# A change to a kernel

A Trainium2 kernel in Tile for eight cores. Each change is traced through the code before it is run; then its result is given, and at the end why.

## The inputs

From the reference program:

~~~python
kernel_name = 'mk_macaron_d1_jaxref_r4_8deaf8'
~~~

The reference program's inputs, by name, type and shape, before any split over the cores:

~~~text
L0_attn_h: bfloat16 [2, 2048, 256]
L0_attn_down_w: bfloat16 [64, 256]
L0_attn_up_w: bfloat16 [256, 64]
L0_attn_conv_w: bfloat16 [3, 64, 4]
L0_attn_conv_b: bfloat16 [3, 64]
L0_attn_Wr_w: bfloat16 [3, 64, 64]
L0_attn_Wr_b: bfloat16 [3, 64]
L0_attn_Wi_w: bfloat16 [3, 64, 64]
L0_attn_Wi_b: bfloat16 [3, 64]
L0_attn_log_a: bfloat16 [3, 64]
L0_attn_out_w: bfloat16 [3, 64, 64]
L0_attn_norm_w: bfloat16 [3, 64]
L0_ffn_Wr: bfloat16 [256, 8]
L0_ffn_br: bfloat16 [8]
L0_ffn_ln_g: bfloat16 [256]
L0_ffn_ln_b: bfloat16 [256]
L0_ffn_W1: bfloat16 [8, 256, 1024]
L0_ffn_b1: bfloat16 [8, 1024]
L0_ffn_W2: bfloat16 [8, 1024, 256]
L0_ffn_b2: bfloat16 [8, 256]
~~~

## The kernel

This version passes the check below.

~~~python
from concourse import mybir
import concourse.bass as bass
from concourse.libnrt import PhysicalAddress, get_dma_mask_from_physical, logical_to_physical_core_id
NOSYNC = mybir.DependencyInfo(mybir.DependencyClass.NoSync, mybir.DependencyReason.DATA)
BF = mybir.dt.bfloat16
F16 = mybir.dt.float16
F32 = mybir.dt.float32
I32 = mybir.dt.int32
A = mybir.AluOpType
AF = mybir.ActivationFunctionType
AX = mybir.AxisListType
ET = mybir.EngineType
G8 = [list(range(8))]
NE, NL, CH, D, F, T = 8, 3, 64, 256, 1024, 512
def input_shard_spec():
    return {"L0_attn_h": (None, ("core_a", "core_b", "hbm"), None)}
def bc(ap, axis, n):
    u = ap.unsqueeze(axis)
    s = list(u.shape)
    s[axis] = n
    return u.to_broadcast(s)
def kernel(tc, ins, outs):
    nc = tc.nc
    out = outs[0]
    h_in = ins["L0_attn_h"]
    V, S, P, PE = nc.vector, nc.scalar, nc.gpsimd, nc.tensor
    I = {k.replace("L0_", ""): v[:] for k, v in ins.items()}
    import contextlib
    with contextlib.ExitStack() as stk:
        cp = stk.enter_context(tc.sbuf_pool(name="cp", bufs=1))
        wk = stk.enter_context(tc.sbuf_pool(name="wk", bufs=2))
        psz = stk.enter_context(tc.psum_pool(name="psz", bufs=3))
        psy = stk.enter_context(tc.psum_pool(name="psy", bufs=2))
        psm = stk.enter_context(tc.psum_pool(name="psm", bufs=2))
        psd = stk.enter_context(tc.psum_pool(name="psd", bufs=1))
        def ct(shape, dt, name):
            return cp.tile(shape, dt, name=name)
        S.preload_act_table_set("natural_log_exp_and_others")
        pid = nc.vector.partition_id()
        ld = nc.sync.dma_start
        x_in = ct([128, 4, D], BF, "x_in")
        ld(out=x_in[:], in_=h_in.rearrange("b (c p) d -> p (b c) d", p=128))
        wr_sb = ct([128, 2, NE], BF, "wr_sb")
        ld(out=wr_sb[:], in_=I["ffn_Wr"].rearrange("(k p) e -> p k e", p=128))
        br_sb = ct([128, NE], BF, "br_sb")
        ld(out=br_sb[:], in_=I["ffn_br"].partition_broadcast(128))
        vec = ct([84, 128], BF, "vec")
        w1 = [ct([128, 2, F], BF, f"w1_{e}") for e in range(NE)]
        w2 = [ct([128, 8, D], BF, f"w2_{e}") for e in range(NE)]
        dwn = ct([CH, D], BF, "dwn")
        upn = ct([128, 2, 2, CH], BF, "upn")
        bdn = ct([128, 3, NL, 128], BF, "bdn")
        cw = ct([128, NL, 4], BF, "cw")
        avn = ct([15, 2, CH], BF, "avn")
        small = [
            (vec[0:64, :], I["ffn_b1"].rearrange("e (t p) -> (e t) p", p=128)),
            (vec[64:80, :], I["ffn_b2"].rearrange("e (t p) -> (e t) p", p=128)),
            (vec[80:82, :], I["ffn_ln_g"].rearrange("(t p) -> t p", p=128)),
            (vec[82:84, :], I["ffn_ln_b"].rearrange("(t p) -> t p", p=128)),
            (dwn[:], I["attn_down_w"]),
        ]
        for j in range(2):
            small.append((upn[:, :, j, :], I["attn_up_w"].rearrange("(k p) c -> p k c", p=128)))
            for q, nm in enumerate(("attn_Wr_w", "attn_Wi_w", "attn_out_w")):
                small.append((bdn[64 * j:64 * j + 64, q, :, 64 * j:64 * j + 64], I[nm].rearrange("l o i -> o l i")))
            small.append((cw[64 * j:64 * j + 64], I["attn_conv_w"].rearrange("l c k -> c l k")))
            for q, nm in enumerate(("attn_conv_b", "attn_Wr_b", "attn_Wi_b", "attn_log_a", "attn_norm_w")):
                small.append((avn[3 * q:3 * q + 3, j, :], I[nm]))
        def ld_small(n):
            for _ in range(min(n, len(small))):
                o, i = small.pop(0)
                ld(out=o, in_=i)
        ident = ct([128, 128], BF, "ident")
        P.memset(ident[:], 0.0)
        P.affine_select(out=ident[:], in_=ident[:], compare_op=A.not_equal, fill=1.0, base=0,
                        pattern=[[-1, 128]], channel_multiplier=1)
        ones = ct([128, 128], BF, "ones")
        P.memset(ones[:], 1.0)
        P.memset(bdn[:], 0.0)
        for e in range(NE):
            ld(out=w1[e][:], in_=I["ffn_W1"][e].rearrange("(k p) f -> p k f", p=128))
            ld_small(2)
            ld(out=w2[e][:], in_=I["ffn_W2"][e].rearrange("(k p) d -> p k d", p=128))
            ld_small(2)
        assert not small
        identh = ct([128, 128], F16, "identh")
        P.tensor_copy(identh[:], ident[:])
        tri = ct([128, 128], BF, "tri")
        P.memset(tri[:], 0.0)
        P.affine_select(out=tri[:], in_=tri[:], compare_op=A.is_ge, fill=1.0, base=0,
                        pattern=[[-1, 128]], channel_multiplier=1)
        onesbd = ct([128, 128], BF, "onesbd")
        P.memset(onesbd[:], 0.0)
        P.memset(onesbd[0:64, 0:64], 1.0 / 64)
        P.memset(onesbd[64:128, 64:128], 1.0 / 64)
        iot_i = ct([128, T], I32, "iot_i")
        P.iota(iot_i[:], [[1, T]], base=0, channel_multiplier=0)
        iot = ct([128, T], F16, "iot")
        P.tensor_copy(iot[:], iot_i[:])
        pio_i = ct([128, 4], I32, "pio_i")
        P.iota(pio_i[:], [[128, 4]], base=0, channel_multiplier=1)
        pio = ct([128, 4], F32, "pio")
        P.tensor_copy(pio[:], pio_i[:])
        io8_i = ct([128, NE], I32, "io8_i")
        P.iota(io8_i[:], [[-1, NE]], base=8, channel_multiplier=0)
        io8 = ct([128, NE], F32, "io8")
        P.tensor_copy(io8[:], io8_i[:])
        zer = ct([128, 256], F32, "zer")
        P.memset(zer[:], 0.0)
        g0 = ct([128, 9, 3], BF, "g0")
        P.memset(g0[:, 0, :], 0.0)
        gs = [ct([128, 9, 6], F32, f"g{l}") for l in range(NL)]
        Sxs = [ct([128, 10], F32, f"Sx{l}") for l in range(NL)]
        for l in range(NL):
            P.memset(gs[l][:, 0, :], 0.0)
            P.memset(Sxs[l][:, 0:2], 0.0)
        xsT = ct([128, 2, 1024], BF, "f_xsT")
        P.memset(xsT[:, :, 512:], 0.0)
        ysT = ct([128, 2, 1024], BF, "f_ysT")
        yws = [ct([128, 2, 512], BF, f"f_yw{j}") for j in range(2)]
        for j in range(2):
            P.memset(yws[j][:], 0.0)
        ev = [ct([128, 8, D], BF, f"ev{c}") for c in range(4)]
        def transposes(dst_ps, srcs):
            for o, i in srcs:
                n = i.shape[0]
                PE.transpose(dst_ps[o], i, ident[:n, :n])
        csum_ps = psm.tile([128, 512], F32, name="m")
        for k in range(2):
            PE.matmul(csum_ps[:, :NE], ones[:], wr_sb[:, k, :], start=(k == 0), stop=(k == 1))
        csum = ct([128, NE], F32, "csum")
        V.tensor_copy(csum[:], csum_ps[:, :NE])
        vt_ps = psm.tile([128, 1024], BF, name="m")
        PE.transpose(vt_ps[:, :84], vec[:], ident[:84, :84])
        vT = ct([128, 84], F32, "vT")
        V.tensor_copy(vT[:], vt_ps[:, :84])
        b1c = lambda e, t: vT[:, e * 8 + t:e * 8 + t + 1]
        b2c = lambda e, t: vT[:, 64 + e * 2 + t:64 + e * 2 + t + 1]
        gc = lambda t: vT[:, 80 + t:81 + t]
        bcl = lambda t: vT[:, 82 + t:83 + t]
        def attn_prep(gate):
            dwT = ct([128, 2, CH], BF, "dwT")
            ps = psm.tile([128, 1024], BF, name="m")
            for k in range(2):
                tc.add_manual_dep(PE.transpose(ps[:, k * CH:k * CH + CH], dwn[:, k * 128:k * 128 + 128], ident[:CH, :CH]).ins,
                                  gate, NOSYNC, reason="after the early experts")
            V.tensor_copy(dwT[:], ps[:, :128].rearrange("p (k c) -> p k c", k=2))
            upT = ct([128, D], BF, "upT")
            ps = psm.tile([128, 1024], BF, name="m")
            for k in range(2):
                tc.add_manual_dep(PE.transpose(ps[:, k * 128:k * 128 + 128], upn[:, k].rearrange("p j c -> p (j c)"), ident[:]).ins,
                                  gate, NOSYNC, reason="after the early experts")
            V.tensor_copy(upT[:], ps[:, :D])
            WT = ct([128, 3, NL, 128], BF, "WT")
            for q in range(3):
                ps = psm.tile([128, 1024], BF, name="m")
                for l in range(NL):
                    tc.add_manual_dep(PE.transpose(ps[:, l * 128:l * 128 + 128], bdn[:, q, l, :], ident[:]).ins,
                                      gate, NOSYNC, reason="after the early experts")
                V.tensor_copy(WT[:, q], ps[:, :NL * 128].rearrange("p (l c) -> p l c", l=NL))
            ps = psm.tile([128, 1024], BF, name="m")
            tc.add_manual_dep(PE.transpose(ps[:, :15], avn[:].rearrange("r j c -> r (j c)"), ident[:15, :15]).ins,
                              gate, NOSYNC, reason="after the early experts")
            av = ct([128, 15], F32, "av")
            V.tensor_copy(av[:], ps[:, :15])
            cb_bf = ct([128, NL], BF, "cb_bf")
            V.tensor_copy(cb_bf[:], av[:, 0:3])
            fw = ct([128, 3, NL, 4, 128], BF, "fw")
            for l in range(NL):
                for q in range(2):
                    P.tensor_tensor(fw[:, q, l], bc(WT[:, q, l, :], 1, 4), bc(cw[:, l, :], 2, 128), op=A.mult)
                P.tensor_tensor(fw[:, 2, l], bc(ident[:], 1, 4), bc(cw[:, l, :], 2, 128), op=A.mult)
            ps = psm.tile([128, 512], F32, name="m")
            for l in range(NL):
                for q in range(2):
                    PE.matmul(ps[:, l * 2 + q:l * 2 + q + 1], WT[:, q, l, :], cb_bf[:, l:l + 1], start=True, stop=True)
            nb = ct([128, NL, 2], F32, "nb")
            V.tensor_tensor(nb[:], ps[:, :6].rearrange("p (l q) -> p l q", q=2),
                            av[:, 3:9].rearrange("p (q l) -> p l q", q=2), op=A.add)
            V.tensor_scalar(nb[:], nb[:], -1.0, None, op0=A.mult)
            la = av[:, 9:12]
            t = [ct([128, NL], F32, f"ls{i}") for i in range(6)]
            V.tensor_scalar(t[0][:], la, -1.0, None, op0=A.mult)
            V.tensor_tensor(t[0][:], t[0][:], la, op=A.min)
            S.activation(t[1][:], t[0][:], AF.Exp)
            V.tensor_scalar(t[2][:], t[1][:], 1.0, None, op0=A.add)
            S.activation(t[3][:], t[2][:], AF.Ln)
            V.tensor_scalar(t[2][:], t[2][:], -1.0, 1e-30, op0=A.add, op1=A.add)
            V.reciprocal(t[2][:], t[2][:])
            V.tensor_scalar(t[3][:], t[3][:], 1e-30, None, op0=A.add)
            V.tensor_tensor(t[3][:], t[3][:], t[2][:], op=A.mult)
            V.tensor_tensor(t[3][:], t[3][:], t[1][:], op=A.mult)
            V.tensor_scalar(t[4][:], la, 0.0, None, op0=A.min)
            V.tensor_tensor(t[4][:], t[4][:], t[3][:], op=A.subtract)
            V.tensor_scalar(t[5][:], t[4][:], -8.0, 1e-19, op0=A.mult, op1=A.max)
            S.activation(t[5][:], t[5][:], AF.Ln)
            uw_ps = psm.tile([128, 512], F32, name="m")
            for k in range(2):
                PE.matmul(uw_ps[:, :NE], upn[:, k].rearrange("p j c -> p (j c)"), wr_sb[:, k, :], start=(k == 0), stop=(k == 1))
            for k in range(2):
                PE.matmul(uw_ps[:, NE:NE + 1], upn[:, k].rearrange("p j c -> p (j c)"), ones[:, 0:1], start=(k == 0), stop=(k == 1))
            usum = ct([128, 1], F32, "usum")
            V.tensor_scalar(usum[:], uw_ps[:, NE:NE + 1], 1.0 / D, None, op0=A.mult)
            UW = ct([128, NE + 1], BF, "UW")
            ucs = ct([128, NE], F32, "ucs")
            V.tensor_scalar(ucs[:], csum[:], usum[:, 0:1], None, op0=A.mult)
            V.tensor_tensor(UW[:, :NE], uw_ps[:, :NE], ucs[:], op=A.subtract)
            V.tensor_copy(UW[:, NE:], usum[:])
            return dict(dwT=dwT, upT=upT, WT=WT, fw=fw, nb=nb, lca=t[5], cb=av[:, 0:3], nw=av[:, 12:15], UW=UW)
        def ln_stats(x, nm):
            st = ct([128, 4, 6], F32, nm + "st")
            mv = ct([128, 4, 2], F32, nm + "mv")
            for c in range(4):
                V.bn_stats(st[:, c, :], x[:, c, :])
            for c in range(4):
                V.bn_aggr(mv[:, c, :], st[:, c, :])
            return mv
        def rstd_of(var, nm, scale, bias, pw=-0.5):
            r = ct([128, 4], F32, nm)
            S.activation(r[:], var, AF.Ln, bias=bias, scale=scale)
            S.activation(r[:], r[:], AF.Exp, scale=pw)
            return r
        reg_reason = "token counts and their prefix sums, at most 512 by construction"
        def ffn(n, lt_, xn, r2, x, outs_, mid_cb, final_cb):
            nm = f"f{n}_"
            mx = ct([128, 4], F32, nm + "mx")
            V.tensor_reduce(mx[:], lt_[:], axis=AX.X, op=A.max)
            key = ct([128, 4, NE], F32, nm + "key")
            V.tensor_tensor(key[:], lt_[:], bc(mx[:], 2, NE), op=A.is_ge)
            V.tensor_tensor(key[:], key[:], bc(io8[:], 1, 4), op=A.mult)
            km = ct([128, 4], F32, nm + "km")
            V.tensor_reduce(km[:], key[:], axis=AX.X, op=A.max)
            ol = ct([128, 4, 2, NE], BF, nm + "ol")
            V.tensor_tensor(ol[:, :, 0, :], key[:], bc(km[:], 2, NE), op=A.is_equal)
            V.tensor_tensor(ol[:, :, 1, :], bc(km[:], 2, NE), bc(io8[:], 1, 4), op=A.is_gt)
            cn_ps = psm.tile([128, 2 * NE], F32, name="m")
            for c in range(4):
                PE.matmul(cn_ps[:], ones[:], ol[:, c].rearrange("p a e -> p (a e)"), start=(c == 0), stop=(c == 3))
            ii = ct([1, 2 * NE], I32, nm + "ii")
            V.tensor_scalar(ii[:, :NE], cn_ps[0:1, :NE], 1.0, None, op0=A.max)
            V.tensor_copy(ii[:, NE:], cn_ps[0:1, NE:])
            pos_ps = psm.tile([128, 4, NE], F32, name="m")
            PE.matmul(pos_ps[:], tri[:], ol[:, :, 0, :], start=True, stop=False)
            for s in range(1, 4):
                PE.matmul(pos_ps[:, s:, :], ones[:], ol[:, :4 - s, 0, :], start=False, stop=False)
            for c in range(4):
                PE.matmul(pos_ps[:], ones[:], bc(ol[:, c, 1, :], 1, 4), start=False, stop=(c == 3))
            pm = ct([128, 4, NE], F32, nm + "pm")
            V.tensor_tensor(pm[:], pos_ps[:], ol[:, :, 0, :], op=A.mult)
            slot = ct([128, 4], F32, nm + "slot")
            V.tensor_reduce(slot[:], pm[:], axis=AX.X, op=A.add)
            Pm = ct([128, 4, T], BF, "f_P")
            for c in range(4):
                lastP = V.tensor_scalar(Pm[:, c, :], iot[:], slot[:, c:c + 1], r2[:, c:c + 1], op0=A.is_equal, op1=A.mult)
            for k in range(2):
                ds_ps = psz.tile([128, 512], F32, name="z")
                for c in range(4):
                    PE.matmul(ds_ps[:], xn[:, c, k * 128:k * 128 + 128], Pm[:, c, :], start=(c == 0), stop=(c == 3))
                V.tensor_scalar(xsT[:, k, :256], ds_ps[:, :256], gc(k), bcl(k), op0=A.mult, op1=A.add)
                S.activation(xsT[:, k, 256:512], ds_ps[:, 256:], AF.Identity, bias=bcl(k), scale=gc(k))
            slh = ct([128, 4], F16, nm + "slh")
            V.tensor_copy(slh[:], slot[:])
            sb_ps = psm.tile([128, 512], F32, name="m")
            for c in range(4):
                PE.matmul(sb_ps[:, c * 128:c * 128 + 128], slh[:, c:c + 1].to_broadcast([128, 128]), identh[:], start=True, stop=True)
            sb = ct([128, T], F16, "f_sb")
            S.activation(sb[:], sb_ps[:], AF.Copy)
            PT = ct([128, 4, T], BF, "f_PT")
            for st in range(4):
                P.tensor_scalar(PT[:, st, :], sb[:], pio[:, st:st + 1], None, op0=A.is_equal)
            ge = ct([128, 4, NE], F32, nm + "ge")
            V.tensor_tensor(ge[:], lt_[:], bc(mx[:], 2, NE), op=A.subtract)
            S.activation(ge[:], ge[:], AF.Exp)
            gt = ct([128, 4], F32, nm + "gt")
            V.tensor_reduce(gt[:], ge[:], axis=AX.X, op=A.add)
            V.reciprocal(gt[:], gt[:])
            V.tensor_scalar(gt[:], gt[:], 0.5, None, op0=A.mult)
            engs = {ET.PE: PE, ET.Activation: S, ET.DVE: V}
            vals = {}
            for et, eng in engs.items():
                li, vv = nc.values_load_multi_w_load_instructions(
                    ii[0:1, :], engines=[et], min_val=0, max_val=512,
                    skip_runtime_bounds_check_because=reg_reason)
                vals[et] = vv
                if et == ET.DVE:
                    for q in li:
                        tc.add_manual_dep(getattr(q, "ins", q), lastP.ins.name, NOSYNC, reason="P first")
            hts = {}
            def shp(et, e):
                r = engs[et].shape_register(n * NE + e)
                return r
            OFF = lambda e: bass.ds(vals[ET.DVE][NE + e], 512)
            def up(e):
                for et, eng in engs.items():
                    eng.move_shape([shp(et, e)], [[(1, vals[et][e])]])
                hT = wk.tile([128, 8, 512], BF, name="hT")
                hts[e] = hT
                if e == 0:
                    xs = xsT[:, :, :512]
                else:
                    xs = wk.tile([128, 2, 512], BF, name="xs")
                    V.tensor_copy(xs[:], xsT[:, :, OFF(e)])
                for t in range(8):
                    z = psz.tile([128, 512], F32, name="z")
                    for k in range(2):
                        mm = PE.matmul(z[:].shape_from_register(shp(ET.PE, e)), w1[e][:, k, t * 128:t * 128 + 128],
                                       xs[:, k, :].shape_from_register(shp(ET.PE, e)),
                                       start=(k == 0), stop=(k == 1))
                    if t in (0, 3, 6):
                        V.tensor_scalar(hT[:, t, :].shape_from_register(shp(ET.DVE, e)),
                                        z[:].shape_from_register(shp(ET.DVE, e)), b1c(e, t), 0.0, op0=A.add, op1=A.max)
                    else:
                        S.activation(hT[:, t, :].shape_from_register(shp(ET.Activation, e)),
                                     z[:].shape_from_register(shp(ET.Activation, e)), AF.Relu, bias=b1c(e, t))
                return mm.ins.name
            def down(e):
                hT = hts[e]
                yw = ysT[:, :, :512] if e == 0 else yws[e % 2]
                for k in range(2):
                    y = psy.tile([128, 512], F32, name="y")
                    for t in range(8):
                        PE.matmul(y[:].shape_from_register(shp(ET.PE, e)), w2[e][:, t, k * 128:k * 128 + 128],
                                  hT[:, t, :].shape_from_register(shp(ET.PE, e)), start=(t == 0), stop=(t == 7))
                    if k == 0:
                        V.tensor_scalar(yw[:, k, :].shape_from_register(shp(ET.DVE, e)), y[:].shape_from_register(shp(ET.DVE, e)),
                                        b2c(e, k), None, op0=A.add)
                    else:
                        S.activation(yw[:, k, :].shape_from_register(shp(ET.Activation, e)), y[:].shape_from_register(shp(ET.Activation, e)),
                                     AF.Identity, bias=b2c(e, k))
                if e > 0:
                    V.tensor_copy(ysT[:, :, OFF(e)], yw[:])
            for e in range(NE):
                last = up(e)
                if e > 0:
                    down(e - 1)
                if e == 4 and mid_cb is not None:
                    mid_cb(last)
            down(NE - 1)
            ys = ct([128, 4, D], BF, "f_ys")
            cbs = [psy.tile([128, 512], F32, name="y") for _ in range(2)]
            acc = lambda c: cbs[c % 2][:, c // 2 * 256:c // 2 * 256 + 256]
            for st in range(4):
                yt_ps = psm.tile([128, 1024], BF, name="m")
                for k in range(2):
                    PE.transpose(yt_ps[:, k * 128:k * 128 + 128], ysT[:, k, st * 128:st * 128 + 128], ident[:])
                if st % 2 == 0:
                    V.tensor_copy(ys[:, st], yt_ps[:, :D])
                else:
                    S.activation(ys[:, st], yt_ps[:, :D], AF.Copy)
            for c in (1, 3, 0, 2):
                for st in range(4):
                    PE.matmul(acc(c), PT[:, st, c * 128:c * 128 + 128], ys[:, st, :], start=(st == 0), stop=(st == 3))
                V.scalar_tensor_tensor(outs_[c], acc(c), gt[:, c:c + 1], x[:, c, :], op0=A.mult, op1=A.add)
                if final_cb is not None:
                    final_cb(c)
        def logits(raw_minus_mean, r1, nm):
            l_ = ct([128, 4, NE], F32, nm + "l")
            V.tensor_tensor(l_[:], raw_minus_mean[:], bc(r1[:], 2, NE), op=A.mult)
            V.tensor_tensor(l_[:], l_[:], bc(br_sb[:], 1, 4), op=A.add)
            return l_
        xt_ps = psm.tile([128, 1024], BF, name="m")
        for k in range(2):
            for c in range(4):
                PE.transpose(xt_ps[:, k * 512 + c * 128:k * 512 + c * 128 + 128], x_in[:, c, k * 128:k * 128 + 128], ident[:])
        xT = ct([128, 2, T], BF, "f_xT")
        S.activation(xT[:, 0], xt_ps[:, :512], AF.Copy)
        S.activation(xT[:, 1], xt_ps[:, 512:], AF.Copy)
        mv = ln_stats(x_in, "f0_")
        r1 = rstd_of(mv[:, :, 1], "f0_r1", 1.0, 1e-5)
        r2 = rstd_of(mv[:, :, 1], "f0_r2", 1.0 + 1e-5, 1e-10)
        lg_ps = psm.tile([128, 4, NE], F32, name="m")
        for c in range(4):
            for k in range(2):
                PE.matmul(lg_ps[:, c, :], xT[:, k, c * 128:c * 128 + 128], wr_sb[:, k, :], start=(k == 0), stop=(k == 1))
        tmp = ct([128, 4, NE], F32, "f0_tmp")
        V.tensor_tensor(tmp[:], bc(csum[:], 1, 4), bc(mv[:, :, 0], 2, NE), op=A.mult)
        V.tensor_tensor(tmp[:], lg_ps[:], tmp[:], op=A.subtract)
        xn = ct([128, 4, D], BF, "f_xn")
        nmn = ct([128, 4], F32, "f0_nm")
        V.tensor_scalar(nmn[:], mv[:, :, 0], -1.0, None, op0=A.mult)
        for c in range(4):
            S.activation(xn[:, c, :], x_in[:, c, :], AF.Identity, bias=nmn[:, c:c + 1])
        x1 = ct([128, 4, D], F32, "x1")
        W = {}
        sta = ct([128, 4, 6], F32, "ast")
        mva = ct([128, 4, 2], F32, "amv")
        lna = ct([128, 4], F32, "lna")
        ra = ct([128, 4], F32, "ra")
        nma = ct([128, 4], F32, "nma")
        xl = ct([128, 4, D], BF, "xl")
        xlT = ct([128, 2, T], BF, "xlT")
        X = wk.tile([128, 259], BF, name="X")
        def x1_done(c):
            b, hf = divmod(c, 2)
            V.bn_stats(sta[:, c, :], x1[:, c, :])
            V.bn_aggr(mva[:, c, :], sta[:, c, :])
            S.activation(lna[:, c:c + 1], mva[:, c, 1:2], AF.Ln, bias=1e-5)
            S.activation(ra[:, c:c + 1], lna[:, c:c + 1], AF.Exp, scale=-0.5)
            V.tensor_scalar(xl[:, c, :], x1[:, c, :], mva[:, c, 0:1], ra[:, c:c + 1], op0=A.subtract, op1=A.mult)
            xl_ps = psm.tile([128, 1024], BF, name="m")
            for k in range(2):
                PE.transpose(xl_ps[:, k * 128:k * 128 + 128], xl[:, c, k * 128:k * 128 + 128], ident[:])
            S.activation(xlT[:, :, c * 128:c * 128 + 128], xl_ps[:, :256].rearrange("p (k t) -> p k t", k=2), AF.Copy)
            x0_ps = psz.tile([128, 512], F32, name="z")
            for k in range(2):
                PE.matmul(x0_ps[64 * b:64 * b + 64, :128], W["dwT"][:, k, :], xlT[:, k, c * 128:c * 128 + 128], start=(k == 0), stop=(k == 1))
            S.activation(X[64 * b:64 * b + 64, 3 + hf * 128:131 + hf * 128], x0_ps[64 * b:64 * b + 64, :128], AF.Copy)
        ffn(0, logits(tmp, r1, "f0_"), xn, r2, x_in, [x1[:, c, :] for c in range(4)],
            lambda g: W.update(attn_prep(g)), x1_done)
        for c in range(4):
            P.memset(ev[c][:, 1:8, :], 0.0)
        with tc.collective(replica_groups=G8, shared_outs=[g0[:, 1:9, :]], sems=1) as cc:
            (recv,) = cc.sems
            inc = cc.remote_dma_broadcast_einops(g0[:, 1:9, :], X[:, 256:259], remote_sem=recv, repeat="R p f -> S p R f")
            cc.wait_inc(recv, inc, acquire=[g0[:, 1:9, :]])
        V.tensor_copy(X[:, 0:3], g0[:, bass.ds(pid, 1), :].squeeze(1))
        sda = ct([128, 4], F32, "sda")
        S.activation(sda[:], lna[:], AF.Exp, scale=0.5)
        lb_ps = psm.tile([128, 4, NE], F32, name="m")
        for c in range(4):
            for k in range(2):
                PE.matmul(lb_ps[:, c, :], xlT[:, k, c * 128:c * 128 + 128], wr_sb[:, k, :], start=(k == 0), stop=(k == 1))
        lbase = ct([128, 4, NE], F32, "lbase")
        V.tensor_tensor(lbase[:], lb_ps[:], bc(sda[:], 2, NE), op=A.mult)
        for l in range(NL):
            zr = psz.tile([128, 512], F32, name="z")
            zi = psz.tile([128, 512], F32, name="z")
            zc = psz.tile([128, 512], F32, name="z")
            for q, z in ((0, zr), (1, zi), (2, zc)):
                for lo in (128, 0):
                    for k in range(4):
                        PE.matmul(z[:, lo:lo + 128], W["fw"][:, q, l, k, :], X[:, lo + k:lo + k + 128], start=(k == 0), stop=(k == 3))
            er = wk.tile([128, 256], F32, name="er")
            ei = wk.tile([128, 256], F32, name="ei")
            u = wk.tile([128, 256], F32, name="u")
            q_ = wk.tile([128, 256], F32, name="q_")
            a = wk.tile([128, 256], F32, name="a")
            with tc.manual_schedule(engines={ET.Activation}):
                S.activation(er[:], zr[:, :256], AF.Exp, bias=W["nb"][:, l, 0:1], scale=-1.0)
                V.tensor_scalar(er[:], er[:], 1e19, None, op0=A.min)
                S.activation(ei[:], zi[:, :256], AF.Exp, bias=W["nb"][:, l, 1:2], scale=-1.0)
                V.tensor_scalar(ei[:], ei[:], 1e19, None, op0=A.min)
                S.activation(er[:], er[:], AF.Ln, bias=1.0)
                S.activation(u[:], er[:], AF.Exp, scale=-1.0, bias=W["lca"][:, l:l + 1])
                S.activation(q_[:], u[:], AF.Exp, scale=-2.0)
                V.tensor_scalar(q_[:], q_[:], -1.0, -1e-19, op0=A.add, op1=A.min)
                S.activation(ei[:], ei[:], AF.Ln, bias=1.0)
                S.activation(a[:], u[:], AF.Exp, scale=-1.0)
                S.activation(q_[:], q_[:], AF.Ln, scale=-1.0)
                S.activation(ei[:], ei[:], AF.Exp, scale=-1.0)
                S.activation(q_[:], q_[:], AF.Exp, scale=0.5)
            Ac = wk.tile([128, 256], F32, name="Ac")
            HA = wk.tile([128, 259], F32, name="HA")
            V.tensor_tensor_scan(Ac[:], a[:], zer[:], 1.0, op0=A.mult, op1=A.add)
            V.tensor_copy(HA[:, 256:259], Ac[:, 253:256])
            Ab = wk.tile([128, 256], BF, name="Ab")
            P.tensor_copy(Ab[:], Ac[:])
            ix = wk.tile([128, 256], F32, name="ix")
            V.scalar_tensor_tensor(ix[:], zc[:, :256], W["cb"][:, l:l + 1], ei[:], op0=A.add, op1=A.mult)
            V.tensor_tensor(ix[:], ix[:], q_[:], op=A.mult)
            V.tensor_tensor_scan(HA[:, 0:256], a[:], ix[:], 0.0, op0=A.mult, op1=A.add)
            g, Sx = gs[l], Sxs[l]
            with tc.collective(replica_groups=G8, shared_outs=[g[:, 1:9, :]], sems=1) as cc:
                (recv,) = cc.sems
                inc = cc.remote_dma_broadcast_einops(g[:, 1:9, :], HA[:, 253:259], remote_sem=recv, repeat="R p f -> S p R f")
                cc.wait_inc(recv, inc, acquire=[g[:, 1:9, :]])
            Hb = wk.tile([128, 256], BF, name="Hb")
            S.activation(Hb[:], HA[:, 0:256], AF.Copy)
            wo = W["WT"][:, 2, l, :]
            y = psy.tile([128, 512], F32, name="y")
            PE.matmul(y[:, 3:259], wo, Hb[:], start=True, stop=False)
            V.tensor_tensor_scan(Sx[:, 2:10], g[:, 1:9, 5], g[:, 1:9, 2], 0.0, op0=A.mult, op1=A.add)
            gk = g[:, bass.ds(pid, 1), :].squeeze(1)
            woc = wk.tile([128, 128], BF, name="woc")
            V.tensor_scalar(woc[:], wo, Sx[:, bass.ds(pid + 1, 1)], None, op0=A.mult)
            Hh = wk.tile([128, 3], BF, name="Hh")
            V.scalar_tensor_tensor(Hh[:], gk[:, 3:6], Sx[:, bass.ds(pid, 1)], gk[:, 0:3], op0=A.mult, op1=A.add)
            PE.matmul(y[:, 3:259], woc[:], Ab[:], start=False, stop=True)
            PE.matmul(y[:, 0:3], wo, Hh[:], start=True, stop=True)
            sq = wk.tile([128, 259], BF, name="sq")
            ss = psy.tile([128, 512], F32, name="y")
            rs = wk.tile([128, 259], F32, name="rs")
            X = wk.tile([128, 259], BF, name="X")
            hv = ((128, 259), (0, 128))
            for lo, hi in hv:
                S.activation(sq[:, lo:hi], y[:, lo:hi], AF.Square)
                PE.matmul(ss[:, lo:hi], onesbd[:], sq[:, lo:hi], start=True, stop=True)
            for lo, hi in hv:
                S.activation(rs[:, lo:hi], ss[:, lo:hi], AF.Ln, bias=1e-6)
                S.activation(rs[:, lo:hi], rs[:, lo:hi], AF.Exp, scale=-0.5)
                V.scalar_tensor_tensor(X[:, lo:hi], y[:, lo:hi], W["nw"][:, l:l + 1], rs[:, lo:hi], op0=A.mult, op1=A.mult)
        x2 = ct([128, 4, D], F32, "x2")
        lg2 = [psm.tile([128, 2, NE + 1], F32, name="m") for _ in range(2)]
        for c in range(4):
            b, hf = divmod(c, 2)
            PE.matmul(lg2[b][:, hf, :], X[64 * b:64 * b + 64, 3 + hf * 128:3 + hf * 128 + 128], W["UW"][64 * b:64 * b + 64, :], start=True, stop=True)
        m2n = ct([128, 4], F32, "m2n")
        for b in range(2):
            V.scalar_tensor_tensor(m2n[:, 2 * b:2 * b + 2], lg2[b][:, :, NE], -1.0, mva[:, 2 * b:2 * b + 2, 0], op0=A.mult, op1=A.subtract)
        xn2 = ct([128, 4, D], BF, "xn2")
        vs = ct([128, 4], F32, "vs")
        sj = ct([128, D], BF, "sj")
        sj2 = ct([128, D], F32, "sj2")
        ens = [psy.tile([128, 512], F32, name="y") for _ in range(2)]
        for c in range(4):
            b, hf = divmod(c, 2)
            en = ens[b][:, hf * 256:hf * 256 + 256]
            PE.matmul(en, X[64 * b:64 * b + 64, 3 + hf * 128:3 + hf * 128 + 128], W["upT"][64 * b:64 * b + 64, :], start=True, stop=True)
            V.scalar_tensor_tensor(x2[:, c, :], en, m2n[:, c:c + 1], x1[:, c, :], op0=A.add, op1=A.add)
            if c == 3:
                V.scalar_tensor_tensor(sj2[:], x2[:, c, :], 1.0, x2[:, c, :], op0=A.mult, op1=A.mult, accum_out=vs[:, c:c + 1])
            else:
                S.activation(sj[:], x2[:, c, :], AF.Square, accum_out=vs[:, c:c + 1])
            P.tensor_copy(xn2[:, c, :], x2[:, c, :])
        r1 = rstd_of(vs[:], "f1_r1", 1.0 / D, 1e-5)
        r2 = rstd_of(vs[:], "f1_r2", (1.0 + 1e-5) / D, 1e-10)
        dps = psd.tile([128, 512], F32, name="d")
        for _ in range(12):
            PE.matmul(dps[:], X[:, 3:131], w1[0][:, 0, :512], start=True, stop=True)
        tmp2 = ct([128, 4, NE], F32, "f1_tmp")
        for b in range(2):
            V.tensor_tensor(tmp2[:, 2 * b:2 * b + 2], lg2[b][:, :, :NE], lbase[:, 2 * b:2 * b + 2], op=A.add)
        def residual(_):
            for c in range(4):
                P.tensor_scalar(x2[:, c, :], x2[:, c, :], m2n[:, c:c + 1], None, op0=A.subtract)
        ffn(1, logits(tmp2, r1, "f1_"), xn2, r2, x2, [ev[c][:, 0, :] for c in range(4)], residual, None)
        with tc.collective(replica_groups=G8, shared_outs=[t[:, 1:8, :] for t in ev], sems=4) as cc:
            for arm in tc.SwitchCoreId([ET.Pool], n=128):
                rank = arm.logical % 8
                if rank == 0:
                    total = 0
                    for r in range(1, 8):
                        src = logical_to_physical_core_id(arm.logical + r, 0)
                        total += bin(get_dma_mask_from_physical(src, int(arm))).count("1")
                    cc.wait_entry_barrier(synchronizes=[])
                    for c in range(4):
                        cc.wait_inc(cc.sems[c], total, acquire=[ev[c][:, 1:8, :]])
                else:
                    dst = PhysicalAddress.from_phys(logical_to_physical_core_id(arm.logical - rank, 0), node_id=0)
                    mask = get_dma_mask_from_physical(int(arm), dst.phys)
                    for c in range(4):
                        cc.remote_dma(ev[c][:, rank, :], ev[c][:, 0, :], remote_sem=cc.sems[c],
                                      pid=dst.pnc, routing_id=dst.rid, dma_engine_mask=mask)
        for c in range(4):
            b, hf = divmod(c, 2)
            eng = nc.sync if c % 2 == 0 else nc.scalar
            eng.dma_start(out=out[b].rearrange("(r h p) d -> h p r d", h=2, p=128)[hf], in_=ev[c][:])
~~~

## The check

Each version is built for the chip and then run in the instruction-level simulator with its race detector on. The run must end, and the outputs must be finite and agree with the reference within bounds. A version can fail by a data race, a semaphore race, a deadlock, NaN or inf, wrong values, a read of memory that it has not written, or a refusal by the build. The simulator fills memory that was never written with NaN and refuses most reads of bytes that still belong to an earlier tile. Tile gives a tile its slot at its first write; tiles of one tag take their slots in the order in which the code first writes them, while other ready work may be reordered; a deadlock over slots is found when the kernel is built. The race detector takes semaphore waits and drains, with what follows from them, as order. Queue order serves between TensorE's matmuls and transposes, except in the row-tile case below; on another engine it does not order a compute instruction's write after an earlier compute instruction's read, whatever the distance. It also counts as data races, when nothing orders them, two engines on one PSUM bank and 32-partition quadrant, reads included; two matmuls from different row tiles of one tiling mode into one bank and quadrant; and two Pool instructions in which different Q7 cores both read or both write the same 16 partitions, the cores being counted from each operand's start partition. A wait on an engine's compute instruction covers its earlier compute instructions. Most reads of SBUF or PSUM bytes last written under another tensor's name are refused, padding included.

## Change 1, to the kernel above

~~~diff
--- before.py
+++ after.py
@@ -29,10 +29,8 @@
     with contextlib.ExitStack() as stk:
         cp = stk.enter_context(tc.sbuf_pool(name="cp", bufs=1))
         wk = stk.enter_context(tc.sbuf_pool(name="wk", bufs=2))
-        psz = stk.enter_context(tc.psum_pool(name="psz", bufs=3))
+        psz = stk.enter_context(tc.psum_pool(name="psz", bufs=6))
         psy = stk.enter_context(tc.psum_pool(name="psy", bufs=2))
-        psm = stk.enter_context(tc.psum_pool(name="psm", bufs=2))
-        psd = stk.enter_context(tc.psum_pool(name="psd", bufs=1))
         def ct(shape, dt, name):
             return cp.tile(shape, dt, name=name)
         S.preload_act_table_set("natural_log_exp_and_others")
@@ -125,40 +123,41 @@
             for o, i in srcs:
                 n = i.shape[0]
                 PE.transpose(dst_ps[o], i, ident[:n, :n])
-        csum_ps = psm.tile([128, 512], F32, name="m")
+        def warm(n, lhs, rhs):
+            d = psz.tile([128, 512], F32, name="z")
+            for _ in range(n):
+                PE.matmul(d[:, :rhs.shape[-1]], lhs, rhs, start=True, stop=True)
+        csum_ps = psz.tile([128, 512], F32, name="z")
         for k in range(2):
             PE.matmul(csum_ps[:, :NE], ones[:], wr_sb[:, k, :], start=(k == 0), stop=(k == 1))
         csum = ct([128, NE], F32, "csum")
         V.tensor_copy(csum[:], csum_ps[:, :NE])
-        vt_ps = psm.tile([128, 1024], BF, name="m")
-        PE.transpose(vt_ps[:, :84], vec[:], ident[:84, :84])
         vT = ct([128, 84], F32, "vT")
-        V.tensor_copy(vT[:], vt_ps[:, :84])
         b1c = lambda e, t: vT[:, e * 8 + t:e * 8 + t + 1]
         b2c = lambda e, t: vT[:, 64 + e * 2 + t:64 + e * 2 + t + 1]
         gc = lambda t: vT[:, 80 + t:81 + t]
         bcl = lambda t: vT[:, 82 + t:83 + t]
         def attn_prep(gate):
             dwT = ct([128, 2, CH], BF, "dwT")
-            ps = psm.tile([128, 1024], BF, name="m")
+            ps = psz.tile([128, 1024], BF, name="z")
             for k in range(2):
                 tc.add_manual_dep(PE.transpose(ps[:, k * CH:k * CH + CH], dwn[:, k * 128:k * 128 + 128], ident[:CH, :CH]).ins,
                                   gate, NOSYNC, reason="after the early experts")
             V.tensor_copy(dwT[:], ps[:, :128].rearrange("p (k c) -> p k c", k=2))
             upT = ct([128, D], BF, "upT")
-            ps = psm.tile([128, 1024], BF, name="m")
+            ps = psz.tile([128, 1024], BF, name="z")
             for k in range(2):
                 tc.add_manual_dep(PE.transpose(ps[:, k * 128:k * 128 + 128], upn[:, k].rearrange("p j c -> p (j c)"), ident[:]).ins,
                                   gate, NOSYNC, reason="after the early experts")
             V.tensor_copy(upT[:], ps[:, :D])
             WT = ct([128, 3, NL, 128], BF, "WT")
             for q in range(3):
-                ps = psm.tile([128, 1024], BF, name="m")
+                ps = psz.tile([128, 1024], BF, name="z")
                 for l in range(NL):
                     tc.add_manual_dep(PE.transpose(ps[:, l * 128:l * 128 + 128], bdn[:, q, l, :], ident[:]).ins,
                                       gate, NOSYNC, reason="after the early experts")
                 V.tensor_copy(WT[:, q], ps[:, :NL * 128].rearrange("p (l c) -> p l c", l=NL))
-            ps = psm.tile([128, 1024], BF, name="m")
+            ps = psz.tile([128, 1024], BF, name="z")
             tc.add_manual_dep(PE.transpose(ps[:, :15], avn[:].rearrange("r j c -> r (j c)"), ident[:15, :15]).ins,
                               gate, NOSYNC, reason="after the early experts")
             av = ct([128, 15], F32, "av")
@@ -170,7 +169,7 @@
                 for q in range(2):
                     P.tensor_tensor(fw[:, q, l], bc(WT[:, q, l, :], 1, 4), bc(cw[:, l, :], 2, 128), op=A.mult)
                 P.tensor_tensor(fw[:, 2, l], bc(ident[:], 1, 4), bc(cw[:, l, :], 2, 128), op=A.mult)
-            ps = psm.tile([128, 512], F32, name="m")
+            ps = psz.tile([128, 512], F32, name="z")
             for l in range(NL):
                 for q in range(2):
                     PE.matmul(ps[:, l * 2 + q:l * 2 + q + 1], WT[:, q, l, :], cb_bf[:, l:l + 1], start=True, stop=True)
@@ -194,7 +193,7 @@
             V.tensor_tensor(t[4][:], t[4][:], t[3][:], op=A.subtract)
             V.tensor_scalar(t[5][:], t[4][:], -8.0, 1e-19, op0=A.mult, op1=A.max)
             S.activation(t[5][:], t[5][:], AF.Ln)
-            uw_ps = psm.tile([128, 512], F32, name="m")
+            uw_ps = psz.tile([128, 512], F32, name="z")
             for k in range(2):
                 PE.matmul(uw_ps[:, :NE], upn[:, k].rearrange("p j c -> p (j c)"), wr_sb[:, k, :], start=(k == 0), stop=(k == 1))
             for k in range(2):
@@ -233,22 +232,26 @@
             ol = ct([128, 4, 2, NE], BF, nm + "ol")
             V.tensor_tensor(ol[:, :, 0, :], key[:], bc(km[:], 2, NE), op=A.is_equal)
             V.tensor_tensor(ol[:, :, 1, :], bc(km[:], 2, NE), bc(io8[:], 1, 4), op=A.is_gt)
-            cn_ps = psm.tile([128, 2 * NE], F32, name="m")
+            cn_ps = psz.tile([128, 2 * NE], F32, name="z")
             for c in range(4):
                 PE.matmul(cn_ps[:], ones[:], ol[:, c].rearrange("p a e -> p (a e)"), start=(c == 0), stop=(c == 3))
             ii = ct([1, 2 * NE], I32, nm + "ii")
             V.tensor_scalar(ii[:, :NE], cn_ps[0:1, :NE], 1.0, None, op0=A.max)
             V.tensor_copy(ii[:, NE:], cn_ps[0:1, NE:])
-            pos_ps = psm.tile([128, 4, NE], F32, name="m")
+            pos_ps = psz.tile([128, 4, NE], F32, name="z")
             PE.matmul(pos_ps[:], tri[:], ol[:, :, 0, :], start=True, stop=False)
             for s in range(1, 4):
                 PE.matmul(pos_ps[:, s:, :], ones[:], ol[:, :4 - s, 0, :], start=False, stop=False)
             for c in range(4):
-                PE.matmul(pos_ps[:], ones[:], bc(ol[:, c, 1, :], 1, 4), start=False, stop=(c == 3))
+                lastpos = PE.matmul(pos_ps[:], ones[:], bc(ol[:, c, 1, :], 1, 4), start=False, stop=(c == 3))
             pm = ct([128, 4, NE], F32, nm + "pm")
             V.tensor_tensor(pm[:], pos_ps[:], ol[:, :, 0, :], op=A.mult)
             slot = ct([128, 4], F32, nm + "slot")
             V.tensor_reduce(slot[:], pm[:], axis=AX.X, op=A.add)
+            if n == 0:
+                vt_ps = psz.tile([128, 1024], BF, name="z")
+                tc.add_manual_dep(PE.transpose(vt_ps[:, :84], vec[:], ident[:84, :84]).ins, lastpos.ins.name, NOSYNC, reason="router first")
+                S.activation(vT[:], vt_ps[:, :84], AF.Copy)
             Pm = ct([128, 4, T], BF, "f_P")
             for c in range(4):
                 lastP = V.tensor_scalar(Pm[:, c, :], iot[:], slot[:, c:c + 1], r2[:, c:c + 1], op0=A.is_equal, op1=A.mult)
@@ -260,7 +263,7 @@
                 S.activation(xsT[:, k, 256:512], ds_ps[:, 256:], AF.Identity, bias=bcl(k), scale=gc(k))
             slh = ct([128, 4], F16, nm + "slh")
             V.tensor_copy(slh[:], slot[:])
-            sb_ps = psm.tile([128, 512], F32, name="m")
+            sb_ps = psz.tile([128, 512], F32, name="z")
             for c in range(4):
                 PE.matmul(sb_ps[:, c * 128:c * 128 + 128], slh[:, c:c + 1].to_broadcast([128, 128]), identh[:], start=True, stop=True)
             sb = ct([128, T], F16, "f_sb")
@@ -306,7 +309,7 @@
                         mm = PE.matmul(z[:].shape_from_register(shp(ET.PE, e)), w1[e][:, k, t * 128:t * 128 + 128],
                                        xs[:, k, :].shape_from_register(shp(ET.PE, e)),
                                        start=(k == 0), stop=(k == 1))
-                    if t in (0, 3, 6):
+                    if t in (2, 5):
                         V.tensor_scalar(hT[:, t, :].shape_from_register(shp(ET.DVE, e)),
                                         z[:].shape_from_register(shp(ET.DVE, e)), b1c(e, t), 0.0, op0=A.add, op1=A.max)
                     else:
@@ -333,6 +336,8 @@
                 last = up(e)
                 if e > 0:
                     down(e - 1)
+                if n == 0:
+                    warm(2, hts[e][:, 7, :128], w1[0][:, 0, :512])
                 if e == 4 and mid_cb is not None:
                     mid_cb(last)
             down(NE - 1)
@@ -340,7 +345,7 @@
             cbs = [psy.tile([128, 512], F32, name="y") for _ in range(2)]
             acc = lambda c: cbs[c % 2][:, c // 2 * 256:c // 2 * 256 + 256]
             for st in range(4):
-                yt_ps = psm.tile([128, 1024], BF, name="m")
+                yt_ps = psz.tile([128, 1024], BF, name="z")
                 for k in range(2):
                     PE.transpose(yt_ps[:, k * 128:k * 128 + 128], ysT[:, k, st * 128:st * 128 + 128], ident[:])
                 if st % 2 == 0:
@@ -358,20 +363,21 @@
             V.tensor_tensor(l_[:], raw_minus_mean[:], bc(r1[:], 2, NE), op=A.mult)
             V.tensor_tensor(l_[:], l_[:], bc(br_sb[:], 1, 4), op=A.add)
             return l_
-        xt_ps = psm.tile([128, 1024], BF, name="m")
+        xt_ps = psz.tile([128, 1024], BF, name="z")
         for k in range(2):
             for c in range(4):
                 PE.transpose(xt_ps[:, k * 512 + c * 128:k * 512 + c * 128 + 128], x_in[:, c, k * 128:k * 128 + 128], ident[:])
         xT = ct([128, 2, T], BF, "f_xT")
         S.activation(xT[:, 0], xt_ps[:, :512], AF.Copy)
-        S.activation(xT[:, 1], xt_ps[:, 512:], AF.Copy)
+        xt_last = S.activation(xT[:, 1], xt_ps[:, 512:], AF.Copy)
         mv = ln_stats(x_in, "f0_")
         r1 = rstd_of(mv[:, :, 1], "f0_r1", 1.0, 1e-5)
         r2 = rstd_of(mv[:, :, 1], "f0_r2", 1.0 + 1e-5, 1e-10)
-        lg_ps = psm.tile([128, 4, NE], F32, name="m")
+        lg_ps = psz.tile([128, 4, NE], F32, name="z")
         for c in range(4):
             for k in range(2):
                 PE.matmul(lg_ps[:, c, :], xT[:, k, c * 128:c * 128 + 128], wr_sb[:, k, :], start=(k == 0), stop=(k == 1))
+        warm(8, xT[:, 0, :128], xT[:, 1])
         tmp = ct([128, 4, NE], F32, "f0_tmp")
         V.tensor_tensor(tmp[:], bc(csum[:], 1, 4), bc(mv[:, :, 0], 2, NE), op=A.mult)
         V.tensor_tensor(tmp[:], lg_ps[:], tmp[:], op=A.subtract)
@@ -379,7 +385,8 @@
         nmn = ct([128, 4], F32, "f0_nm")
         V.tensor_scalar(nmn[:], mv[:, :, 0], -1.0, None, op0=A.mult)
         for c in range(4):
-            S.activation(xn[:, c, :], x_in[:, c, :], AF.Identity, bias=nmn[:, c:c + 1])
+            tc.add_manual_dep(S.activation(xn[:, c, :], x_in[:, c, :], AF.Identity, bias=nmn[:, c:c + 1]).ins,
+                              xt_last.ins.name, NOSYNC, reason="router first")
         x1 = ct([128, 4, D], F32, "x1")
         W = {}
         sta = ct([128, 4, 6], F32, "ast")
@@ -396,8 +403,12 @@
             V.bn_aggr(mva[:, c, :], sta[:, c, :])
             S.activation(lna[:, c:c + 1], mva[:, c, 1:2], AF.Ln, bias=1e-5)
             S.activation(ra[:, c:c + 1], lna[:, c:c + 1], AF.Exp, scale=-0.5)
-            V.tensor_scalar(xl[:, c, :], x1[:, c, :], mva[:, c, 0:1], ra[:, c:c + 1], op0=A.subtract, op1=A.mult)
-            xl_ps = psm.tile([128, 1024], BF, name="m")
+            if c in (1, 0):
+                V.scalar_tensor_tensor(nma[:, c:c + 1], mva[:, c, 0:1], -1.0, ra[:, c:c + 1], op0=A.mult, op1=A.mult)
+                S.activation(xl[:, c, :], x1[:, c, :], AF.Identity, bias=nma[:, c:c + 1], scale=ra[:, c:c + 1])
+            else:
+                V.tensor_scalar(xl[:, c, :], x1[:, c, :], mva[:, c, 0:1], ra[:, c:c + 1], op0=A.subtract, op1=A.mult)
+            xl_ps = psz.tile([128, 1024], BF, name="z")
             for k in range(2):
                 PE.transpose(xl_ps[:, k * 128:k * 128 + 128], xl[:, c, k * 128:k * 128 + 128], ident[:])
             S.activation(xlT[:, :, c * 128:c * 128 + 128], xl_ps[:, :256].rearrange("p (k t) -> p k t", k=2), AF.Copy)
@@ -416,7 +427,7 @@
         V.tensor_copy(X[:, 0:3], g0[:, bass.ds(pid, 1), :].squeeze(1))
         sda = ct([128, 4], F32, "sda")
         S.activation(sda[:], lna[:], AF.Exp, scale=0.5)
-        lb_ps = psm.tile([128, 4, NE], F32, name="m")
+        lb_ps = psz.tile([128, 4, NE], F32, name="z")
         for c in range(4):
             for k in range(2):
                 PE.matmul(lb_ps[:, c, :], xlT[:, k, c * 128:c * 128 + 128], wr_sb[:, k, :], start=(k == 0), stop=(k == 1))
@@ -430,6 +441,7 @@
                 for lo in (128, 0):
                     for k in range(4):
                         PE.matmul(z[:, lo:lo + 128], W["fw"][:, q, l, k, :], X[:, lo + k:lo + k + 128], start=(k == 0), stop=(k == 3))
+            warm(16, X[:, 3:131], w1[0][:, 0, :256])
             er = wk.tile([128, 256], F32, name="er")
             ei = wk.tile([128, 256], F32, name="ei")
             u = wk.tile([128, 256], F32, name="u")
@@ -455,6 +467,7 @@
             V.tensor_copy(HA[:, 256:259], Ac[:, 253:256])
             Ab = wk.tile([128, 256], BF, name="Ab")
             P.tensor_copy(Ab[:], Ac[:])
+            warm(10, Ab[:, :128], w1[0][:, 0, :256])
             ix = wk.tile([128, 256], F32, name="ix")
             V.scalar_tensor_tensor(ix[:], zc[:, :256], W["cb"][:, l:l + 1], ei[:], op0=A.add, op1=A.mult)
             V.tensor_tensor(ix[:], ix[:], q_[:], op=A.mult)
@@ -469,6 +482,7 @@
             wo = W["WT"][:, 2, l, :]
             y = psy.tile([128, 512], F32, name="y")
             PE.matmul(y[:, 3:259], wo, Hb[:], start=True, stop=False)
+            warm(5, Hb[:, :128], w1[0][:, 0, :256])
             V.tensor_tensor_scan(Sx[:, 2:10], g[:, 1:9, 5], g[:, 1:9, 2], 0.0, op0=A.mult, op1=A.add)
             gk = g[:, bass.ds(pid, 1), :].squeeze(1)
             woc = wk.tile([128, 128], BF, name="woc")
@@ -490,7 +504,7 @@
                 S.activation(rs[:, lo:hi], rs[:, lo:hi], AF.Exp, scale=-0.5)
                 V.scalar_tensor_tensor(X[:, lo:hi], y[:, lo:hi], W["nw"][:, l:l + 1], rs[:, lo:hi], op0=A.mult, op1=A.mult)
         x2 = ct([128, 4, D], F32, "x2")
-        lg2 = [psm.tile([128, 2, NE + 1], F32, name="m") for _ in range(2)]
+        lg2 = [psz.tile([128, 2, NE + 1], F32, name="z") for _ in range(2)]
         for c in range(4):
             b, hf = divmod(c, 2)
             PE.matmul(lg2[b][:, hf, :], X[64 * b:64 * b + 64, 3 + hf * 128:3 + hf * 128 + 128], W["UW"][64 * b:64 * b + 64, :], start=True, stop=True)
@@ -501,10 +515,10 @@
         vs = ct([128, 4], F32, "vs")
         sj = ct([128, D], BF, "sj")
         sj2 = ct([128, D], F32, "sj2")
-        ens = [psy.tile([128, 512], F32, name="y") for _ in range(2)]
+        ens = [psz.tile([128, 512], F32, name="z") for _ in range(2)] + [psy.tile([128, 512], F32, name="y") for _ in range(2)]
         for c in range(4):
             b, hf = divmod(c, 2)
-            en = ens[b][:, hf * 256:hf * 256 + 256]
+            en = ens[c][:, :256]
             PE.matmul(en, X[64 * b:64 * b + 64, 3 + hf * 128:3 + hf * 128 + 128], W["upT"][64 * b:64 * b + 64, :], start=True, stop=True)
             V.scalar_tensor_tensor(x2[:, c, :], en, m2n[:, c:c + 1], x1[:, c, :], op0=A.add, op1=A.add)
             if c == 3:
@@ -514,9 +528,7 @@
             P.tensor_copy(xn2[:, c, :], x2[:, c, :])
         r1 = rstd_of(vs[:], "f1_r1", 1.0 / D, 1e-5)
         r2 = rstd_of(vs[:], "f1_r2", (1.0 + 1e-5) / D, 1e-10)
-        dps = psd.tile([128, 512], F32, name="d")
-        for _ in range(12):
-            PE.matmul(dps[:], X[:, 3:131], w1[0][:, 0, :512], start=True, stop=True)
+        warm(10, X[:, 3:131], w1[0][:, 0, :512])
         tmp2 = ct([128, 4, NE], F32, "f1_tmp")
         for b in range(2):
             V.tensor_tensor(tmp2[:, 2 * b:2 * b + 2], lg2[b][:, :, :NE], lbase[:, 2 * b:2 * b + 2], op=A.add)
~~~

### Trace

1. The diff, in order.
 - Pools: `psz` goes from 3 to 6 slots; `psm` and `psd` are removed.
 - `warm` is added: a `z` tile that takes n independent matmuls and is never read.
 - `csum_ps`, the `attn_prep` tiles, `cn_ps`, `pos_ps`, `sb_ps`, `yt_ps`, `xt_ps`, `lg_ps`, `xl_ps`, `lb_ps` and `lg2` move from tag `m` to tag `z`.
 - `vt_ps` moves into `ffn`, under `n == 0`, after `lastpos`; its copy moves to ScalarE.
 - The Relu split changes from `(0, 3, 6)` to `(2, 5)`.
 - `warm(2, hts[e][:, 7, :128], w1[0][:, 0, :512])` enters the expert loop for n = 0.
 - `xt_last` gates the four `xn` activations.
 - For c in (1, 0), `xl` is made on ScalarE with `nma`.
 - Warms are added on `xT`, `X`, `Ab` and `Hb`.
 - `ens` becomes four tiles, two `z` and two `y`; the 12 `dps` matmuls become `warm(10, ...)`.

2. PSUM space. Before: 3 + 2 + 2 + 1 = 8 banks. After: 6 + 2 = 8. The largest `z` tile is `[128, 1024]` BF or `[128, 512]` F32, 2048 bytes each, one bank. The Trainium skill gives 8 banks of 2 KiB per partition, so the pools fit exactly.

3. Can the six `z` slots close a cycle? Front: csum, xt, lg, warm, cn, pos, vt, ds0, ds1, sb. Each one's reader depends only on data of earlier tiles: `tmp` reads `lg_ps` and csum, `pm` reads `pos_ps`, and `vT` is written by ScalarE from `vt_ps`. The ds readers need `vT`, whose `vt_ps` is first written ahead of ds0 in code order, and `lastpos` precedes both. No tile held here waits on a later `z` tile.

4. Slots in a layer: `zr`, `zi`, `zc`, warm on X, warm on Ab, warm on Hb, exactly six. `zc` is held until `ix`, which needs `ei` from `zi`. `Ab` needs `Ac`, thus `a`, thus `zr`. `Hb` needs `HA`, thus `zc`. None of these waits on a later tile. The next layer's `zr` takes the slot of a tile whose reader has finished.

5. Slots at the end: `lg2` 2, `ens` 2, warm 1, then ffn(1)'s `cn_ps` is the sixth. `lg2` is let go by `m2n` and `tmp2`, which need `lbase`, already derived from an earlier tile. `ens[2]` and `ens[3]` take `y` slots after the last `y` and `ss`, which end with `X`, itself an input to `ens`. The order is satisfiable.

6. Banks and row tiles. `ens[c]` gives each c its own bank, so the matmuls from partitions 0 to 63 and from 64 to 127 do not share one. `lg2[b]` stays split by b. The warm tiles have only TensorE as writer and no reader, and live tiles do not share a bank. No collision appears.

7. New ordering edges. `xn` after `xt_last`: both are ScalarE instructions, and `xt_last` needs only `xt_ps`. The `vt` transpose after `lastpos`: both are on TensorE, and `pos_ps` needs `ol`, which does not need `vT`. `b1c`, `b2c`, `gc` and `bcl` are first read after the copy into `vT`. The edges point forward.

8. `xl` for c = 1 and 0: `nma` is `ct([128, 4], F32, "nma")`, already declared. Column c is written by `scalar_tensor_tensor` as −mean·ra and then read as the bias. The result, x·ra − mean·ra, equals the old form.

9. Who writes the operands of the warms, in full width? `xT[:, 0, :128]` and `xT[:, 1]`: both Copy activations write 512 columns. `X[:, 3:131]` in layer 0: `x1_done` writes columns 3 to 130 for hf = 0 on both partition halves; in later layers `hv` covers 0 to 258. `Ab[:, :128]` and `Hb[:, :128]` are written over all 256 columns. `w1[0]` is loaded whole. These close.

10. The remaining one is `hts[e][:, 7, :128]`. Who writes columns 0 to 127 of row t = 7? With 7 not in `(2, 5)`, the writer is `S.activation(hT[:, t, :].shape_from_register(shp(ET.Activation, e)), ...)`. The shape comes from `eng.move_shape([shp(et, e)], [[(1, vals[et][e])]])`, with step 1 and count `vals[et][e]`. That value is `ii[:, e]`, loaded from `V.tensor_scalar(ii[:, :NE], cn_ps[0:1, :NE], 1.0, None, op0=A.max)`: the expert's token count, at least 1.

11. Can the counts all reach 128? `ol[:, :, 0, :]` marks one expert per token, and a core has 4 · 128 = 512 tokens, so the eight counts sum to 512. Eight counts of 128 would need 1024. At most four experts can reach 128, so at least four per core fall short; the average is 64. With a count of 64, columns 64 to 127 of `hT[:, 7]` are not written by this tile.

12. Does anything else fill them? `hT = wk.tile([128, 8, 512], BF, name="hT")` has no memset. By contrast `yws` is memset and `xsT[:, :, 512:]` is memset, because those are read at full width. `down` reads `hT` only through the same register shape, so before this change the tail was never touched.

13. By trip. e = 0 and e = 1 take the two fresh `hT` slots; if count 0 is 64, the tail is never-written memory, NaN in the simulator, loaded as stationary columns. At e = 2 the slot was held by expert 0's tile, so a tail below that tile's count still belongs to the earlier tile and the rest was never written. At e = 7 the slot is expert 5's. Every expert with a count below 128 reads such bytes, whichever counts the draw gives.

14. Does it matter that `d` is never read? NaN there would not reach an output. The offence is the read itself, for the operand of a real matmul; the run does not need the product to be consumed.

15. Weighing. Slots, banks, edges and the other warm operands close. The `hT` read is certain on every schedule, since no input makes all eight counts reach 128. The forecast is a refused read of unwritten or stale bytes in ffn(0); NaN is only the content of some of those same bytes.

Verdict before the run: it reads memory that it has not written, or goes out of bounds (chance of passing: 7 in 100).

### Result

The version read memory that it had not written, or went out of bounds.

~~~text
concourse.bass_interp.WorkerFailure: Worker process crashed during simulation: 1 (exit code 1), 2 (exit code 1), 3 (exit code 1), 4 (exit code 1), 5 (exit code 1), 6 (exit code 1), 7 (exit code 1), 8 (exit code 1)
Worker 1 raised RuntimeError: Attempt to read data for sbuf tensor hT_492 (id: 91) accessed memory that's partially uninitialized
(The other workers' errors are in this exception's `raised`, and on stderr.)
~~~

## Trying a fix

Step 10 found this fault: `hT_492` (id 91), which worker 1 reports as partially uninitialized, is a tile of `hts[e]`, and the read is the 128-column operand of `warm(2, ...)`. A repair needs an operand written at every count, still made by expert e.

~~~diff
--- before.py
+++ after.py
@@ -338,5 +338,5 @@
                     down(e - 1)
                 if n == 0:
-                    warm(2, hts[e][:, 7, :128], w1[0][:, 0, :512])
+                    warm(2, hts[e][:, 7, 0:1].to_broadcast([128, 128]), w1[0][:, 0, :512])
                 if e == 4 and mid_cb is not None:
                     mid_cb(last)
~~~

The count is at least 1, so column 0 of row 7 is always written. Repeating it keeps a 128-column stationary operand and the dependency on expert e, and adds no tile. `slh` already feeds a matmul through the same `to_broadcast([128, 128])`. The PSUM total stays at 8 banks. The remaining risk is a bank race later in the kernel that the early stop hid; the bank step makes that unlikely. Chance of passing: 87 in 100.

The patched version passed the check.

The pass confirms that the slice of `hts[e]` was the fault and that no slot, bank or order fault lay behind it; the patched version was not run on a chip. The patch cures the read and adds no order. It gives up only the variety of the stationary columns, which are now copies of one. The cause's "still made by expert e" is more than a cure needs: the fully written `xs` would serve as well.

## Why change 1 failed

The rule is the check's own: the operands of a real matmul must be written before they are read, even when the product goes unused. Before the change `down` read `hT` only through the same register shape that wrote it, so the tail stayed untouched. On a chip (not run) stray bytes would only feed a `d` that nothing reads, and the next tile in that bank begins with a `start=True` matmul or a transpose of 2-byte elements, either of which overwrites what it writes instead of adding to it, as the Trainium skill's page on PSUM describes.

The trace in hindsight. The forecast was right. Steps 10 to 13 decided it, and their numbers hold when recounted. One clause is false: step 5 says that `m2n` and `tmp2` need `lbase`, but only `tmp2` reads it, while `m2n` reads `lg2` and `mva`; its conclusion stands. The result confirms step 14, that the read itself stops the run. The failure came during simulation, so the build had found no deadlock over slots, as steps 3 to 5 held. The failing run left the bank reasoning of step 6 open; the patched version keeps those lines and passed the check.

To carry over. When a dummy matmul borrows a tile as operand, compare its fixed slice with what the writers cover; a tile written through `shape_from_register` is filled only up to a runtime count unless a memset or a full-width copy fills the rest.
